# A change to a kernel

A Trainium2 kernel in raw Bass. Each change is traced through the code before it is run; then its result is given, and at the end why.

## The inputs

From the reference program:

~~~python
kernel_name = 'mk_gnn_preln_d4_gnn_r8_d1b04e'
~~~

The reference program's inputs, by name, type and shape:

~~~text
x: float32 [6250, 96]
src: int32 [206250]
dst: int32 [206250]
edge_attr_32: float32 [206250, 32]
edge_attr_96: float32 [206250, 96]
L0_gnn_W1: float32 [96, 192]
L0_gnn_b1: float32 [192]
L0_gnn_W2: float32 [192, 96]
L0_gnn_b2: float32 [96]
L0_gnn_eps: float32 [1]
L1_gnn_We: float32 [32, 96]
L1_gnn_be: float32 [96]
L1_gnn_W1: float32 [96, 96]
L1_gnn_b1: float32 [96]
L1_gnn_W2: float32 [96, 96]
L1_gnn_b2: float32 [96]
L1_gnn_gamma: float32 [96]
L1_gnn_beta: float32 [96]
L2_gnn_W_in: float32 [96, 96]
L2_gnn_b_in: float32 [96]
L2_gnn_gcn_W: float32 [3, 96, 96]
L2_gnn_gcn_b: float32 [3, 96]
L2_gnn_W_out: float32 [96, 96]
L2_gnn_b_out: float32 [96]
L3_gnn_W: float32 [3, 96, 96]
L3_gnn_att_src: float32 [3, 4, 24]
L3_gnn_att_dst: float32 [3, 4, 24]
L3_gnn_bias: float32 [3, 96]
~~~

## The kernel

This version passes the check below. Parts that the changes do not touch are left out, as marked.

~~~python
import concourse.bass as bass
from concourse import mybir
from contextlib import ExitStack
def gnn_kernel(nc, x, src, dst, edge_attr_32, edge_attr_96, L0_W1, L0_b1, L0_W2, L0_b2, L0_eps,
               L1_We, L1_be, L1_W1, L1_b1, L1_W2, L1_b2, L1_gamma, L1_beta,
               L2_W_in, L2_b_in, L2_gcn_W, L2_gcn_b, L2_W_out, L2_b_out,
               L3_W, L3_att_src, L3_att_dst, L3_bias, out):
    f32, i32, bf16, f16 = mybir.dt.float32, mybir.dt.int32, mybir.dt.bfloat16, mybir.dt.float16
    ALU, ACT, AX = mybir.AluOpType, mybir.ActivationFunctionType, mybir.AxisListType
    DVE, PE, SP, ACTE = (mybir.EngineType.DVE, mybir.EngineType.PE, mybir.EngineType.SP,
                         mybir.EngineType.Activation)
    ds = bass.ds
    P = 128
    N, D = x.shape
    E = src.shape[0]
    DE = edge_attr_32.shape[1]
    LAYERS, HEADS, C = L3_att_src.shape
    WT = D + HEADS
    NB = -(-N // P)
    Q = 4
    NG = -(-NB // Q)
    NBP = NG * Q
    FULL = N // P
    REST = N - FULL * P
    U = 8
    BT = P // HEADS
    TILES = -(-(-(-E // P) + NB) // BT) * BT
    STEPS = -(-TILES // P) * P
# ... lines 29 to 34 left out
    BG = BT // U
# ... lines 36 to 43 left out
    KC = -(-STEPS // P)
# ... lines 45 to 50 left out
    WIDE = Q * P
# ... lines 52 to 55 left out
    ROWS_OF_STRIP = 2
    STRIPS = -(-NB // ROWS_OF_STRIP)
# ... lines 58 to 70 left out
    assert SORTED < LOCAL and (PADS + 1) * P * LOCAL < 1 << 26 and SORTED <= 1 << 11
    ctx = ExitStack()
    with ctx:
        def sb(name, shape, dt=f32):
            return ctx.enter_context(nc.sbuf_tensor("sb_" + name, shape, dt))
        def sem(name):
# ... lines 77 to 83 stand in the diff
        dst_rows = dram("dst_rows", [ET, P], i32)
        rel_rows = dram("rel_rows", [STEPS, P], bf16)
        src_cols = dram("src_cols", [P, SIXES * SIX * U], i32)
        bounds_kept = dram("bounds_kept", [P, NB * PARTS * D], bf16)
        X = sb("X", [P, NBP, D])
        H = sb("H", [P, NBP, D])
        ACC = sb("ACC", [P, NBP, WT])
# ... lines 91 to 99 left out
        HG = sb("HG", [P, 8 * U * P + 8 * U * WT])
# ... lines 101 to 109 left out
        iota_row = sb("iota_row", [P, P])
        iota_col = sb("iota_col", [P, 1])
        ident = sb("ident", [P, P])
        ones = sb("ones", [P, P])
        WTS = sb("WTS", [D, 11, D])
# ... lines 115 to 117 left out
        BCOL = sb("BCOL", [D, 3 + LAYERS - 1])
# ... lines 119 to 121 left out
        stat = sb("stat", [P, 2, NBP])
        epsp = sb("epsp", [P, 1])
        valid = sb("valid", [P, 1])
        plan = sb("plan", [P, 8])
        fronts_of = sb("fronts_of", [P, NBP])
# ... lines 127 to 131 left out
        H_flat = H[:, :, :].rearrange("p b d -> p (b d)")
        ACC_flat = ACC[:, :, :].rearrange("p b d -> p (b d)")
        G_flat = HG[:, 8 * U * P:8 * U * (P + WT)]
        HOT_flat = HG[:, 0:8 * U * P]
# ... lines 136 to 138 left out
        zT, hid = (a.rearrange("p (q a) -> p q a", q=2) for a in (
            EA_flat[:, 0:1024], G_flat[:, 8 * U * WT - 1024:8 * U * WT]))
        assert 4 * STEPS + P // BT * P <= 8 * U * P
# ... lines 142 to 147 stand in the diff
        TURNS, MADE = PARTS * D, PARTS * D + P
        assert MADE + D == 512 and NB * PARTS * D <= BATCHES * (3 * P + 1 + HEADS)
        assert RING * ROWS_OF_STRIP * WIDE // 2 <= 8 * U * WT - 1024 and NB * PARTS * D // 2 <= 7 * U * P
        parted = EA_flat[:, 1024:1024 + Q * D].rearrange("p (b d) -> p b d", d=D)
        fronts = [EA_flat[:, n * WIDE // 2:(n + 1) * WIDE // 2].bitcast(bf16)
# ... lines 153 to 197 left out
        ACCF = ACC[:, :, 0:D]
# ... lines 199 to 201 left out
        sums = [ctx.enter_context(nc.psum_tensor(f"sums{j}", [P, 2, 512], f32)) for j in range(2)]
        lane_tiles = sb("lane_tiles", [P, 3, KC])
        psA, psB, psC, psD = (ctx.enter_context(nc.psum_tensor(f"ps{c}", [P, 512], f32)) for c in "ABCD")
        def row(n):
            return ROWS[:, n:n + 1, :]
        R_L0B2, R_BE, R_L1B2, R_GAMMA, R_BETA, R_BIN, R_BOUT = range(7)
        R_GCNB, R_GATB, R_ASRC, R_ADST = 7, 7 + LAYERS, 7 + 2 * LAYERS, 7 + 3 * LAYERS
        W_L0A, W_L0B, W_L0C, W_L0D, W_L11, W_L12, W_IN, W_GCN, W_OUT = 0, 1, 2, 3, 4, 5, 6, 7, 10
        TURNED = [W_IN, W_GCN, W_GCN + 1, W_GCN + 2, W_OUT]
        x_in, dst_in, const_in, weights_in = sem("x_in"), sem("dst_in"), sem("const_in"), sem("weights_in")
        src_in, places_in, zeros_ready = sem("src_in"), sem("places_in"), sem("zeros_ready")
        filled, row_filled = sem("filled"), sem("row_filled")
        zeroed = [sem(f"zeroed{g}") for g in range(NG)]
        slots_ready, scattered, landed = sem("slots_ready"), [sem(f"scattered{n}") for n in range(2)], sem("landed")
        keys_sorted, keys_turned, due_ready = sem("keys_sorted"), sem("keys_turned"), sem("due_ready")
        parts_ready = sem("parts_ready")
        attr_in = [sem(f"attr_in_ring{n}") for n in range(RING0)]
        tiles_loaded, tiles_cast, tiles_turned = sem("tiles_loaded"), sem("tiles_cast"), sem("tiles_turned")
        cols_made, cols_stored, cols_in = sem("cols_made"), sem("cols_stored"), sem("cols_in")
        iota_done, consts_done = sem("iota_done"), sem("consts_done")
        setup_operand, setup_product = sem("setup_operand"), sem("setup_product")
        plan_ready = sem("plan_ready")
        rows_in, windows_in = sem("rows_in"), sem("windows_in")
        chain = sem("chain")
        var_ready, root_ready = sem("var_ready"), sem("root_ready")
# ... lines 227 to 232 stand in the diff
        cuts_product, cuts_copied = sem("cuts_product"), sem("cuts_copied")
        CUTS = [(q, c) for q in range(P // BT) for c in range(0, KC, 4)]
        rel_rows_made, rel_rows_stored = sem("rel_rows_made"), sem("rel_rows_stored")
        result_ready, out_done = sem("result_ready"), sem("out_done")
        NAMES = ["idx_ready", "attr_in0", "attr_in1", "hot_built", "rows_ready",
                 "seg_done", "acc_step", "ea_flipped", "ea_lifted", "ea_product", "summed",
                 "apart_made", "st_ready", "d_product", "row_in0", "row_in1",
# ... lines 240 to 246 stand in the diff
            "sums_made", "sums_taken", "front_made", "front_taken")} | {n: 1 for n in (
            "lifted", "taken", "hid_ready", "ea_lifted", "summed", "hot_built")} | {
# ... lines 249 to 254 left out
        ALL_STRIPS = NG * STRIPS
# ... lines 256 to 258 left out
            return len([j for j in range(before) if slot_of_strip(l, j) == slot])
        spread = {n: NG for n in ("sums_made", "sums_added", "sums_taken", "front_built")}
# ... lines 261 to 267 stand in the diff
        MOVES = {
            "sum_attr": segment,
            "sum_relu": gather | segment | attrs | {"ea_flipped": LOADS, "ea_lifted": LOADS,
                                                    "ea_product": 2 * LOADS, "summed": 2 * LOADS},
            "chase": chase,
            "attend": segment | {"idx_ready": BATCHES, "rows_ready": GROUPS // 2, "lane_step": LANE_STEPS * BATCHES,
                                 "lane_ask": LANE_ASKS * BATCHES, "lane_reply": LANE_ASKS * BATCHES,
                                 "exponent": 2 * BATCHES, "exp_made": 2 * BATCHES}
                      | {n: GROUPS for n in ("st_ready", "d_product")} | {f"row_in{n}": 16 * GROUPS // 4 for n in range(2)},
# ... lines 277 to 295 stand in the diff
        LATE_FLIP_AT, LATE_PRODUCT_AT = 18, 22
        def in_pairs(body):
            for g in range(NG):
                body(g, g % 2)
        GATHERED = {name: [sem(f"gathered{slot}_{name}") for slot in range(SIX if kind != "attend" else 2)]
                    for name, kind in PLAN if "idx_ready" in MOVES[kind]}
        class Stage:
            def __init__(self, name):
                n = [a for a, _ in PLAN].index(name)
                self.base = {s: START.get(s, 0) + sum(MOVES[k].get(s, 0) for _, k in PLAN[:n]) for s in NAMES}
                self.gathered = GATHERED.get(name)
                self.end = {s: self.base[s] + MOVES[PLAN[n][1]].get(s, 0) for s in NAMES}
        def freed(t, slots):
            return t.base["seg_done"] - slots
        def places(ring, k, n, engine):
            row, top = (32, RING0 * U - 1) if ring is ring0 else (0, RING1 * U - 1)
# ... lines 312 to 322 left out
        def blocks_in(g):
            return NB - Q * g if g == NG - 1 else Q
        BANKS = [(psA, psB, psC, psD), (sums[0][:, 0], sums[0][:, 1], sums[1][:, 0], sums[1][:, 1])]
        block = ctx.enter_context(nc.Block())
        @block.sync
        def _(sp):
# ... lines 329 to 331 left out
            sp.dma_start(dst_rows[ET - 1:ET, P - REM:P], dst[E - REM:E].unsqueeze(0)).then_inc(rows_in, 16)
# ... lines 333 to 337 left out
            sp.dma_start(X[:, 0:FULL, :], x[0:FULL * P, :].rearrange("(b p) d -> p b d", p=P)).then_inc(x_in, 16)
            sp.wait_ge(consts_done, 2)
            sp.dma_start(X[0:REST, FULL, :], x[FULL * P:N, :]).then_inc(x_in, 16)
# ... lines 341 to 344 left out
            for n, m in [(R_GCNB, L2_gcn_b), (R_GATB, L3_bias),
                         (R_ASRC, L3_att_src.rearrange("l h c -> l (h c)")),
                         (R_ADST, L3_att_dst.rearrange("l h c -> l (h c)"))]:
                sp.dma_start(ROWS[:, n:n + LAYERS, :], m.partition_broadcast(P)).then_inc(const_in, 16)
            sp.dma_start(epsp[:, :], L0_eps.partition_broadcast(P)).then_inc(const_in, 16)
            with nc.allow_non_contiguous_dma(reason="three short columns"):
                sp.dma_start(BCOL[:, 0:2], L0_b1.rearrange("(q d) -> d q", q=2)).then_inc(const_in, 16)
                sp.dma_start(BCOL[:, 2:3], L1_b1.rearrange("(d a) -> d a", a=1)).then_inc(const_in, 16)
                sp.dma_start(BCOL[:, 3:3 + LAYERS - 1], L3_bias[0:LAYERS - 1, :].rearrange("l d -> d l")).then_inc(const_in, 16)
            sp.dma_start(WTS[:, W_L0A:W_L0B + 1, :], L0_W1.rearrange("k (q n) -> k q n", q=2)).then_inc(weights_in, 16)
            sp.dma_start(WTS[:, W_L0C:W_L0D + 1, :], L0_W2.rearrange("(q k) n -> k q n", q=2)).then_inc(weights_in, 16)
            sp.dma_start(WTS[:, W_L11, :], L1_W1).then_inc(weights_in, 16)
            sp.dma_start(WTS[:, W_L12, :], L1_W2).then_inc(weights_in, 16)
            sp.dma_start(WTS[:, W_IN, :], L2_W_in).then_inc(weights_in, 16)
            sp.dma_start(WTS[:, W_GCN:W_GCN + LAYERS, :], L2_gcn_W.rearrange("l a b -> a l b")).then_inc(weights_in, 16)
            sp.dma_start(WTS[:, W_OUT, :], L2_W_out).then_inc(weights_in, 16)
# ... lines 361 to 371 stand in the diff
                    sp.wait_ge(SEM["taken"], g + (t.base["taken"] + 1))
                    sp.dma_start(by_block[:, ds(Q * g, Q), :], of[:, ds(Q * g, Q), :]).then_inc(table_stored, 16)
# ... lines 374 to 402 left out
            def chase_strips(t):
                def load(b, columns):
                    for k in range(STRIPS):
                        n = min(ROWS_OF_STRIP, NB - ROWS_OF_STRIP * k)
                        sp.wait_ge(SEM["strip_read"], STRIPS * b + (t.base["strip_read"] + k + 1 - CHASE_RING))
                        sp.dma_start(chase_ring[:, k % CHASE_RING, 0:n, 0:columns],
                                     counts[ds(b, 1), :, ROWS_OF_STRIP * k:ROWS_OF_STRIP * k + n, 0:columns].squeeze(0))\
                          .then_inc(SEM[f"strip_in{k % CHASE_RING}"], 16)
                sp.wait_ge(due_ready, 2)
                with sp.Fori(0, NG // 2) as pair:
                    for half in range(2):
                        sp.wait_ge(landed, nc.sync.value_load(due[0:1, ds(2 * pair + half, 1)], min_val=1, max_val=LANDINGS))
# ... lines 415 to 420 stand in the diff
                    of = min(ROWS_OF_STRIP, NB - ROWS_OF_STRIP * k)
                    columns = WIDE if n else 2 * P
                    sp.wait_ge(SEM["strip_read"], t.base["strip_read"] + j + 1 - RING)
                    sp.dma_start(ring[:, slot_of_strip(l, j), 0:of, 0:columns],
                                 counts[group_of(n), :, ROWS_OF_STRIP * k:ROWS_OF_STRIP * k + of, 0:columns])\
# ... lines 426 to 440 left out
            sp.wait_ge(rel_rows_stored, 16)
            sp.wait_ge(table_ready, 1)
# ... lines 443 to 451 stand in the diff
            sp.wait_ge(SEM["taken"], Stage("gcn").base["taken"] + 1)
            for l in range(LAYERS):
                load_strips(Stage(f"flow{l}"), l)
            for l in range(LAYERS):
                store_groups(Stage(f"gat{l}"), gat_table, ACC)
                load_rows(Stage(f"attend{l}"), l)
            sp.wait_ge(rel_rows_stored, 16)
            for n, (at, count) in enumerate(PIECES[:-1]):
                sp.wait_ge(result_ready, n + 1)
                sp.dma_start(out[at * P:(at + count) * P, :].rearrange("(b p) d -> p b d", p=P),
                             X[:, at:at + count, :]).then_inc(out_done, 16)
            sp.wait_ge(result_ready, len(PIECES))
            sp.dma_start(out[FULL * P:N, :], X[0:REST, FULL, :]).then_inc(out_done, 16)
            sp.wait_ge(out_done, 16 * len(PIECES))
        @block.gpsimd
        def _(pool):
# ... lines 468 to 509 left out
            def stored(n):
                pool.wait_ge(table_stored, STORED[n])
# ... lines 512 to 516 left out
            for n in range(LANDINGS):
# ... lines 518 to 523 left out
                for f in range(n, SORTED, P):
                    pool.indirect_dma_start(every_count, bass.IndirectOffsetOnAxis(ap=slot_of[:, f:f + 1], axis=0),
                                            tally[:, f:f + 1], None).then_inc(scattered[n % 2], 16)
# ... lines 527 to 536 stand in the diff
            act.wait_ge(zeros_ready, 1)
            FILL = [NG - 1, *range(NG - 1)]
            def tell_filled(n):
                act.wait_ge(zeroed[FILL[n]], 16)
                act.sem_inc(filled, 1)
            for n, g in enumerate(FILL):
                width = WIDE if g < NG - 1 else 2 * P
                act.dma_start(counts[g, :, 0:NB, 0:width],
                              zeros[:, 0:width].unsqueeze(1).broadcast_to([P, NB, width])).then_inc(zeroed[g], 16)
# ... lines 546 to 550 left out
            def root(to, of):
                roots[0] += 1
                act.wait_ge(var_ready, roots[0])
                nc.scalar.activation(to, of, ACT.Sqrt).then_inc(root_ready, 1)
            def lift(t, bias=None):
                how = {} if bias is None else {"bias": BCOL[:, bias:bias + 1]}
                def copy(g, half):
                    act.wait_ge(SEM["flipped"], g + (t.base["flipped"] + 1))
                    act.wait_ge(SEM["made"], g + (t.base["made"] - 1))
                    nc.scalar.activation(zT[0:D, half, :], psA[0:D, :], ACT.Copy if bias is None else ACT.Relu, **how)\
                      .then_inc(SEM["lifted"], 1)
                in_pairs(copy)
            def lift_mlp(t, halves, bias):
                def copy(g, half):
                    act.wait_ge(SEM["flipped"], g + (t.base["flipped"] + 1))
                    nc.scalar.activation(zT[0:D, half, :], psA[0:D, :], ACT.Copy).then_inc(SEM["lifted"], 1)
                    for q in range(halves):
                        act.wait_ge(SEM["hid_product"], halves * g + (t.base["hid_product"] + q + 1))
                        nc.scalar.activation(hid[0:D, q, :], (psB, psC)[q][0:D, :], ACT.Relu,
                                             bias=BCOL[:, bias + q:bias + q + 1]).then_inc(SEM["hid_ready"], 1)
                in_pairs(copy)
            for n, (q, c) in enumerate(CUTS):
                act.wait_ge(cuts_product, n + 1)
                to = CUT[:, 4 * c + q:min(4 * (c + 4), BATCHES):4, 0:P]
                nc.scalar.activation(to, (psA, psB, psC, psD)[n % 4][:, 0:to.shape[1] * P].rearrange("p (b e) -> p b e", e=P),
                                     ACT.Copy, scale=-BIG).then_inc(cuts_copied, 1)
            def hot_of(t, to, k, n, slots, place=0):
                act.wait_ge(SEM["seg_done"], n + (freed(t, slots) + 1))
                act.wait_ge(SEM["hot_built"], n + t.base["hot_built"])
                for c in range(U):
                    last = nc.scalar.activation(apart[place][:, c, :], iota_row[:, :], ACT.Abs,
                                                bias=REL_neg[place][:, ds(k + c, 1)])
# ... lines 583 to 598 left out
            act.dma_start(src_cols, src_turned[:, 0:SIXES * SIX * U]).then_inc(cols_stored, 16)
            act.wait_ge(cols_stored, 16)
# ... lines 601 to 608 stand in the diff
                half %= 2
                nc.scalar.activation(EA[:, half, U * DE:U * DE + 2 * P], psA[:, 0:2 * P], ACT.Copy)\
                  .then_inc(SEM["ea_lifted"], 1)
            def relu(slot, at):
                act.wait_ge(SEM["summed"], at)
                rows = ring1[:, ds(U * slot, U), :]
                nc.scalar.activation(rows, rows, ACT.Relu).then_inc(SEM["rows_ready"], 1)
# ... lines 616 to 633 left out
            for l in range(LAYERS):
                t = Stage(f"flow{l}")
                for n in range(NG):
                    g, banks = group_of(n), BANKS[(n + l) % 2]
# ... lines 638 to 684 left out
        def _(pe):
# ... lines 686 to 688 left out
            given = [0]
# ... lines 690 to 732 left out
            for n, (q, c) in enumerate(CUTS):
                if n >= 4:
                    pe.wait_ge(cuts_copied, n - 3)
                width = min(4, KC - c) * P
# ... lines 737 to 758 left out
            def mlp_stage(t, z, halves, w1, w2):
                def hidden(g, half):
                    pe.wait_ge(SEM["lifted"], g + (t.base["lifted"] + 1))
                    pe.wait_ge(SEM["hid_ready"], halves * g + t.base["hid_ready"])
                    for h in range(halves):
                        nc.tensor.matmul((psB, psC)[h][0:D, :], WTS[:, w1 + h, :], zT[0:D, half, :],
                                         start=True, stop=True).then_inc(SEM["hid_product"], 1)
                def product(g):
                    pe.wait_ge(SEM["hid_ready"], halves * g + (t.base["hid_ready"] + halves))
                    pe.wait_ge(SEM["taken"], g + t.base["taken"])
                    for q in range(Q):
                        for h in range(halves):
                            last = nc.tensor.matmul(psD[:, q * D:(q + 1) * D], hid[0:D, h, q * P:(q + 1) * P],
                                                    WTS[:, w2 + h, :], start=(h == 0), stop=(h == halves - 1))
                    last.then_inc(SEM["made"], 1)
                flip_blocks(t, z, 0)
                for g in range(NG):
                    hidden(g, g % 2)
                    if g + 1 < NG:
                        flip_blocks(t, z, g + 1)
                    product(g)
            def segment_group(t, it, unroll, n, hot, slot, width):
                bank = sums[n % 2]
# ... lines 782 to 800 left out
            def chase_stage(t):
                def total(n, half, columns):
                    pe.wait_ge(SEM["sums_taken"], n + (t.base["sums_taken"] - 1))
                    for k in range(STRIPS):
                        slot = k % CHASE_RING
                        pe.wait_ge(SEM[f"strip_in{slot}"], 16 * STRIPS // CHASE_RING * n
                                   + (t.base[f"strip_in{slot}"] + 16 * (k // CHASE_RING + 1)))
                        for r in range(min(ROWS_OF_STRIP, NB - ROWS_OF_STRIP * k)):
                            s = ROWS_OF_STRIP * k + r
                            for q, bank in enumerate(banks_of[half][0:columns // P]):
                                last = nc.tensor.matmul(bank[:, 0:PARTS * D], chase_ring[:, slot, r, q * P:(q + 1) * P],
                                                        row_parts[:, s, :, :].rearrange("p t d -> p (t d)"),
                                                        start=(s == 0), stop=(s == NB - 1))
# ... lines 814 to 833 stand in the diff
                pe.wait_ge(SEM["lifted"], t.base["lifted"] + n - 1)
                for q in range(blocks_in(g)):
                    last = nc.tensor.transpose(banks[q][0:D, TURNS:MADE], H[:, Q * g + q, 0:D], ident[:, :])
                last.then_inc(SEM["flipped"], 1)
            def product_of_sums(t, l, n, w):
                g, banks = group_of(n), BANKS[(n + l) % 2]
                pe.wait_ge(SEM["lifted"], t.base["lifted"] + n + 1)
                pe.wait_ge(SEM["taken"], t.base["taken"] + n - 1)
# ... lines 842 to 844 left out
                last.then_inc(SEM["made"], 1)
            def flow_stage(l, t, before):
                parts = parts_of[l % 2]
                weights = (W_GCN + l + 1, W_OUT)[l == LAYERS - 1]
                def strip(j, banks, fronts_follow):
# ... lines 850 to 857 left out
                    last.then_inc(SEM["strip_read"], 1)
                def add_fronts(n, banks):
                    pe.wait_ge(SEM["front_built"], t.base["front_built"] + n + 1)
                    for q, bank in enumerate(banks):
                        last = nc.tensor.matmul(bank[:, 0:PARTS * D], fronts[(n + l) % 2][:, q, :],
                                                front_parts.rearrange("p t d -> p (t d)"), start=False, stop=True)
                    last.then_inc(SEM["sums_made"], 1)
# ... lines 865 to 878 left out
                pe.wait_ge(SEM["strip_read"], t.base["strip_read"] + STRIPS)
                pe.sem_inc(SEM["virtual_made"], 1)
                for n in range(1, NG):
                    banks = BANKS[(n + l) % 2]
                    flip_at, product_at = (FLIP_AT, PRODUCT_AT) if n > 1 else (LATE_FLIP_AT, LATE_PRODUCT_AT)
                    pe.wait_ge(SEM["sums_taken"], t.base["sums_taken"] + n - 1)
                    pe.wait_ge(SEM["taken"], t.base["taken"] + n - 1)
                    for k in range(STRIPS):
# ... lines 887 to 891 left out
                        if n == 1 and k == STRIPS // 2:
                            pe.wait_ge(SEM["virtual_ready"], t.base["virtual_ready"] + 1)
# ... lines 894 to 899 left out
            tile_sums(Stage("L0"), D + 1)
            pe.wait_ge(SEM["acc_step"], Stage("L0").end["acc_step"])
            pe.wait_ge(tiles_cast, 1)
            for c in range(KC):
                last = nc.tensor.transpose(sums[c // 8][:, c // 4 % 2, c % 4 * P:(c % 4 + 1) * P],
                                           src_turning[:, c * P:(c + 1) * P], ident[:, :])
# ... lines 906 to 913 stand in the diff
                pe.wait_ge(SEM[f"attr_in{half}"], attr_at)
                pe.wait_ge(SEM["ea_lifted"], t.base["ea_lifted"] + g0)
                for q in range(2):
                    last = nc.tensor.transpose(psA[:, q * P:(q + 1) * P], EA[:, half, q * P:(q + 1) * P], ident[:, :])
# ... lines 918 to 940 left out
            pe.wait_ge(SEM["taken"], Stage("gcn").end["taken"])
# ... lines 942 to 945 left out
            for l in range(LAYERS):
                dense_stage(Stage(f"gat{l}"), ACC if l else H, WG[:, l, :], WT + HEADS)
                t2 = Stage(f"attend{l}")
                def logits(it, n):
# ... lines 950 to 952 left out
                    bank, at = (psA, psB)[n // BG % 2], n % BG * U * part
# ... lines 954 to 1008 left out
        def _(dve):
            done = [0]
            v = nc.vector
            def link(ins):
                done[0] += 1
                ins.then_inc(chain, 1)
                dve.wait_ge(chain, done[0])
# ... lines 1016 to 1200 left out
            def root(ins):
                roots[0] += 1
                ins.then_inc(var_ready, 1)
                dve.wait_ge(root_ready, roots[0])
            def over_blocks(vec):
                return vec.broadcast_to([P, NBP, D])
            def over_features(col):
                return col.unsqueeze(2).broadcast_to([P, NBP, D])
            def normalise(part=slice(0, NBP), count=NBP):
                x_of, h_of, squares = X[:, part, :], H[:, part, :], ACC[:, part, 0:D]
                mean, deviation = stat[:, 0, part], stat[:, 1, part]
                each = lambda col: col.unsqueeze(2).broadcast_to([P, count, D])
                link(v.tensor_reduce(mean, x_of, AX.X, ALU.add))
                link(v.tensor_scalar(mean, mean, 1.0 / D, None, ALU.mult))
                link(v.tensor_tensor(h_of, x_of, each(mean), ALU.subtract))
                link(v.tensor_tensor(squares, h_of, h_of, ALU.mult))
                link(v.tensor_reduce(mean, squares, AX.X, ALU.add))
                root(v.tensor_scalar(mean, mean, 1.0 / D, LN_EPS, ALU.mult, ALU.add))
                link(v.reciprocal(mean, deviation))
                link(v.scalar_tensor_tensor(h_of, h_of, 0.0, each(mean), ALU.max, ALU.mult))
# ... lines 1221 to 1315 left out
            def take(t, use, banks=(psD, psC), prepare=None, width=D):
                def use_group(g, half):
                    dve.wait_ge(SEM["made"], g + (t.base["made"] + 1))
                    use(g, banks[half][:, 0:Q * width].rearrange("p (b d) -> p b d", b=Q)).then_inc(SEM["taken"], 1)
                def prepare_group(g):
                    ins = prepare(g)
                    ins.then_inc(SEM["prepared"], 1)
                if not prepare:
                    v.memset(plan[:, 7:8], 0.0).then_inc(SEM["prepared"], NG)
                    in_pairs(use_group)
                else:
                    for g in range(AHEAD):
                        prepare_group(g)
                    for g in range(NG):
                        if g + AHEAD < NG:
                            prepare_group(g + AHEAD)
                        use_group(g, g % 2)
                dve.wait_ge(SEM["taken"], t.end["taken"])
            banks_of = [(sums[0][:, 0], sums[0][:, 1], sums[1][:, 0], sums[1][:, 1]), (psA, psB, psC, psD)]
# ... lines 1335 to 1345 stand in the diff
                    for q in range(blocks_of):
                        last = v.tensor_reduce(parted[:, q, :], whole(banks_of[half][q]), AX.X, ALU.add)
                    last.then_inc(SEM["sums_added"], 1)
# ... lines 1349 to 1361 stand in the diff
                dve.wait_ge(SEM["sums_made"], t.end["sums_made"])
                link(v.tensor_reduce(front_sums, whole(banks_of[0][1]), AX.X, ALU.add))
                for n in range(PARTS - 1):
                    link(v.tensor_copy(front_parts[:, n, :], front_sums))
                    link(v.tensor_tensor(front_sums, front_sums, front_parts[:, n, :], ALU.subtract))
# ... lines 1367 to 1381 stand in the diff
                    g = group_of(n)
                    v.tensor_tensor(fronts[(n + l) % 2], iota_row[:, :].unsqueeze(1).broadcast_to([P, Q, P]),
                                    fronts_of[:, Q * g:Q * g + Q].unsqueeze(2).broadcast_to([P, Q, P]), ALU.is_equal)\
                     .then_inc(SEM["front_built"], 1)
                def use(n):
                    g, banks = group_of(n), BANKS[(n + l) % 2]
# ... lines 1388 to 1393 left out
                    v.tensor_tensor(to, to, parted[:, 0:blocks_in(g), :], ALU.add).then_inc(SEM["sums_taken"], 1)
                    dve.wait_ge(SEM["sums_taken"], t.base["sums_taken"] + n + 1)
                def hop(n):
                    g = group_of(n)
                    count = blocks_in(g)
                    part = slice(Q * g, Q * g + count)
                    into, agg = H[:, part, :], ACC[:, part, 0:D]
                    v.tensor_tensor(agg, agg, dinv[:, part].unsqueeze(2).broadcast_to([P, count, D]), ALU.mult)\
                     .then_inc(SEM["hop_step"], 1)
                    dve.wait_ge(SEM["hop_step"], t.base["hop_step"] + 2 * n + 1)
                    v.tensor_tensor(agg, agg, row(R_GCNB + l).broadcast_to([P, count, D]), ALU.add)\
                     .then_inc(SEM["hop_step"], 1)
                    dve.wait_ge(SEM["hop_step"], t.base["hop_step"] + 2 * n + 2)
                    v.scalar_tensor_tensor(into, agg, 0.0, into, ALU.max, ALU.add).then_inc(SEM["prepared"], 1)
                def split(n):
                    g = group_of(n)
                    count = blocks_in(g)
# ... lines 1411 to 1413 left out
                    v.tensor_tensor(rest, ACC[:, part, 0:D], parts[:, part, 0, :], ALU.subtract).then_inc(SEM["part_step"], 1)
                    dve.wait_ge(SEM["part_step"], t.base["part_step"] + 2 * n + 1)
                    v.tensor_copy(parts[:, part, 1, :], rest).then_inc(SEM["part_step"], 1)
# ... lines 1417 to 1420 left out
                def give_out(n):
                    g = group_of(n)
                    count = blocks_in(g)
# ... lines 1424 to 1439 left out
                v.tensor_copy(front_parts[:, PARTS - 1, :], front_sums).then_inc(SEM["virtual_ready"], 1)
# ... lines 1441 to 1468 left out
                n = min(512, KC * P - c)
                last = v.tensor_copy(src_turned[:, c:c + n], sums[c // 1024][:, c // 512 % 2, 0:n])
# ... lines 1471 to 1490 stand in the diff
                for q in range(2):
                    dve.wait_ge(SEM["ea_product"], 2 * g + (t1.base["ea_product"] + q + 1))
                    rows = ring1[:, ds(U * at + 4 * q, 4), :]
                    v.tensor_tensor(rows, rows, (psB, psC)[q][:, 0:4 * D].rearrange("p (k d) -> p k d", k=4), ALU.add)\
# ... lines 1495 to 1507 left out
            v.tensor_reduce(hot0, by_feature, AX.X, ALU.add).then_inc(feature_sums, 1)
# ... lines 1509 to 1513 left out
            v.tensor_reduce(hot1, ACC[:, 0:NB, 0:D].rearrange("p b d -> p d b"), AX.X, ALU.add).then_inc(feature_sums, 1)
# ... lines 1515 to 1527 left out
            def part_step(ins, g, n):
                ins.then_inc(SEM["part_step"], 1)
                dve.wait_ge(SEM["part_step"], PARTED * g + (t.base["part_step"] + n))
            def split(g, p):
                part, rest = slice(Q * g, Q * g + blocks_in(g)), parted[:, 0:blocks_in(g), :]
                row = ACC[:, part, 0:D]
# ... lines 1534 to 1545 left out
            for l in range(LAYERS):
# ... lines 1547 to 1557 left out
                def sources(it, half):
                    v.tensor_copy(NOW[:, half, 0:BT], IDX[:, ds(2 * BT * it + BT * half, BT)])\
                     .then_inc(SEM["idx_ready"], 1)
                for half in range(2):
                    sources(0, half)
                for s in range(PARTS):
# ... lines 1564 to 1570 stand in the diff
                t = Stage(f"attend{l}")
                leaky = lambda to, of: v.scalar_tensor_tensor(to, of, SLOPE, of, ALU.mult, ALU.max)
                run, scan, diag = LW[:, 0, 0:P], LW[:, 1, 0:P], LW[:, 2, :]
# ... lines 1574 to 1589 left out
                def turned(it, n):
# ... lines 1591 to 1593 left out
                    v.tensor_scalar(ST[n % 2], row_now[:, n % 4, :].rearrange("p (k e) -> p k e", k=U),
                                    iota_col[:, 0:1], None, ALU.is_equal).then_inc(SEM["st_ready"], 1)
# ... lines 1596 to 1758 left out
~~~

## The check

Each version is built for the chip and then run in the instruction-level simulator with its race detector on. The run must end, and the outputs must be finite and agree with the reference within bounds. A version can fail by a data race, a semaphore race, a deadlock, NaN or inf, wrong values, a read of memory that it has not written, or a refusal by the build. The simulator fills memory that was never written with NaN and refuses most reads of bytes that still belong to an earlier tile. The race detector takes semaphore waits and drains, with what follows from them, as order. Queue order serves between TensorE's matmuls and transposes, except in the row-tile case below; on another engine it does not order a compute instruction's write after an earlier compute instruction's read, whatever the distance. It also counts as data races, when nothing orders them, two engines on one PSUM bank and 32-partition quadrant, reads included; two matmuls from different row tiles of one tiling mode into one bank and quadrant; and two Pool instructions in which different Q7 cores both read or both write the same 16 partitions, the cores being counted from each operand's start partition. A wait on an engine's compute instruction covers its earlier compute instructions. Most reads of SBUF or PSUM bytes last written under another tensor's name are refused, padding included.

## Change 1, to the kernel above

~~~diff
--- before.py
+++ after.py
@@ -77,7 +77,7 @@
             return ctx.enter_context(nc.semaphore(name))
         def dram(name, shape, dt):
             return nc.dram_tensor(name, shape, dt, kind="Internal").ap()
-        table = dram("feature_table", [NBP * P, D], f32)
+        table = dram("feature_table", [NB * P, D], f32)
         gat_table = dram("attention_table", [NBP * P, WT], f32)
         counts = dram("edge_counts", [PADS + 1, P, SRCS, WIDE], f16)
         src_rows = dram("src_rows", [ET, P], i32)
@@ -142,6 +142,12 @@
         ring = G_flat[:, 0:RING * ROWS_OF_STRIP * WIDE // 2].bitcast(f16)\
                      .rearrange("p (r s n) -> p r s n", r=RING, s=ROWS_OF_STRIP)
         chase_ring = ring[:, 0:CHASE_RING, :, :]
+        given = [HOT_flat[:, 6 * U * P + n * Q * D:6 * U * P + (n + 1) * Q * D].rearrange("p (b d) -> p b d", d=D)
+                 for n in range(2)]
+        hidden = [hid, G_flat[:, 0:1024].rearrange("p (q a) -> p q a", q=2)]
+        early_fronts = [H_flat[:, g * WIDE // 2:(g + 1) * WIDE // 2].bitcast(bf16).rearrange("p (q n) -> p q n", q=Q)
+                        for g in range(NG)]
+        assert NG * WIDE // 2 <= 2 * STEPS and WIDE // 2 <= Q * D
         row_parts = HOT_flat[:, 0:NB * PARTS * D // 2].bitcast(bf16).rearrange("p (s t d) -> p s t d", s=NB, t=PARTS)
         bounds_lent = BOUNDS[:, 0:NB * PARTS * D]
         parts_of = [row_parts, bounds_lent.rearrange("p (s t d) -> p s t d", s=NB, t=PARTS)]
@@ -227,6 +233,8 @@
         table_ready, table_stored = sem("table_ready"), sem("table_stored")
         feature_sums, feature_totals = sem("feature_sums"), sem("feature_totals")
         heads_in = sem("heads_in")
+        features_kept = sem("features_kept")
+        features_stored = [sem(f"features_stored{n}") for n in range(2)]
         bounds_saved, bounds_back = sem("bounds_saved"), sem("bounds_back")
         idx_seen = sem("idx_seen")
         rel_ready = sem("rel_ready")
@@ -240,7 +248,7 @@
                  "lane_step", "lane_ask", "lane_reply", "exponent", "exp_made",
                  "strip_read", "sums_made", "sums_added", "sums_taken", "front_built", "front_made", "front_taken", "virtual_ready",
                  "virtual_made",
-                 "prepared", "flipped", "lifted", "hid_product", "hid_ready", "made", "taken", "hop_step", "part_step", "parts_made"]
+                 "prepared", "flipped", "lifted", "hid_product", "hid_ready", "made", "taken", "hop_step", "part_step", "parts_made", "rows_given"]
         NAMES += [f"strip_in{n}" for n in range(RING)]
         SEM = {n: sem(n) for n in NAMES}
         START = {"seg_done": 8, "acc_step": 2 * U, "flipped": 2, "made": 2, "strip_read": RING} | {n: 2 for n in (
@@ -261,7 +269,8 @@
         spread |= {"virtual_made": 1, "virtual_ready": 1, "strip_read": NG * STRIPS}
         spreads = [spread | {f"strip_in{s}": 16 * strips_in_slot(l, s, ALL_STRIPS) for s in range(RING)} for l in range(LAYERS)]
         chase = {n: NG for n in ("sums_made", "sums_added", "sums_taken", "front_built", "front_made", "front_taken")}
-        chase |= {"virtual_ready": 1, "strip_read": NG * STRIPS}
+        chase |= {n: NG for n in ("flipped", "lifted", "made", "taken", "rows_given")}
+        chase |= {"virtual_ready": 1, "strip_read": NG * STRIPS, "hid_product": 2 * NG, "hid_ready": 2 * NG}
         chase |= {f"strip_in{s}": 16 * NG * STRIPS // CHASE_RING for s in range(CHASE_RING)}
         attrs = {"attr_in0": LOADS // 2 * 16, "attr_in1": (LOADS // 2 + 1) * 16, "rows_ready": LOADS}
         dense = {n: NG for n in ("prepared", "flipped", "lifted", "made", "taken")}
@@ -277,19 +286,19 @@
             "dense": dense,
             "split": dense | {"part_step": PARTED * NG},
             "mlp1": dense | {"hid_product": NG, "hid_ready": NG},
-            "mlp2": dense | {"hid_product": 2 * NG, "hid_ready": 2 * NG},
         }
         for l in range(LAYERS):
             MOVES[f"flow{l}"] = spreads[l] | dense | {"hop_step": 2 * NG} \
                                 | ({"part_step": 2 * NG, "parts_made": NG} if l < LAYERS - 1 else {})
-        PLAN = [("L0", "sum_attr"), ("L0sum", "chase"), ("L0mlp", "mlp2"), ("L1", "sum_relu"),
+        PLAN = [("L0", "sum_attr"), ("L0sum", "chase"), ("L1", "sum_relu"),
                 ("L1mlp", "mlp1"), ("in", "dense"), ("gcn", "split")]
         for l in range(LAYERS):
             PLAN += [(f"flow{l}", f"flow{l}")]
         for l in range(LAYERS):
             PLAN += [(f"gat{l}", "dense"), (f"attend{l}", "attend")]
-        STORED = [16] + [16 + 16 * NG * (n + 1) for n in range(LAYERS)]
+        STORED = [16 * NG * (n + 1) for n in range(LAYERS)]
         AHEAD = 3
+        DOWN = [NG - 1 - i for i in range(NG)]
         PIECES = [(0, 16), (16, 16), (32, FULL - 32), (FULL, 1)]
         assert FULL + 1 == NB
         FLIP_AT, PRODUCT_AT = 11, 16
@@ -361,11 +370,6 @@
             sp.dma_start(WG[:, :, 0:D], L3_W.rearrange("l a b -> a l b")).then_inc(weights_in, 16)
             for r in range(P // DE):
                 sp.dma_start(WE[r * DE:(r + 1) * DE, r, :], L1_We).then_inc(weights_in, 16)
-            tables = [0]
-            def store_table(to, of):
-                tables[0] += 1
-                sp.wait_ge(table_ready, tables[0])
-                sp.dma_start(to.rearrange("(b p) d -> p b d", p=P), of).then_inc(table_stored, 16)
             def store_groups(t, to, of):
                 by_block = to.rearrange("(b p) d -> p b d", p=P)
                 with sp.Fori(0, NG) as g:
@@ -415,6 +419,11 @@
                         load(2 * pair + half, WIDE)
                 sp.wait_ge(landed, LANDINGS)
                 load(NG - 1, 2 * P)
+                by_block = table.rearrange("(b p) d -> p b d", p=P)
+                for i, g in enumerate(DOWN):
+                    sp.wait_ge(SEM["rows_given"], t.base["rows_given"] + i + 1)
+                    sp.dma_start(by_block[:, Q * g:Q * g + blocks_in(g), :], given[i % 2][:, 0:blocks_in(g), :])\
+                      .then_inc(features_stored[i % 2], 16)
             def load_strips(t, l):
                 for j in range(ALL_STRIPS):
                     n, k = j // STRIPS, j % STRIPS
@@ -443,9 +452,8 @@
             load_tiles(Stage("L0"), edge_attr_96)
             sp.wait_ge(SEM["seg_done"], Stage("L0").end["seg_done"])
             chase_strips(Stage("L0sum"))
-            tables[0] += 1
-            store_table(table, ACCF)
-            sp.wait_ge(table_stored, STORED[0])
+            for n in range(2):
+                sp.wait_ge(features_stored[n], 16 * len(DOWN[n::2]))
             load_attrs(Stage("L1"), edge_attr_32)
             sp.wait_ge(cuts_copied, len(CUTS))
             sp.dma_start(bounds_kept, bounds_lent).then_inc(bounds_saved, 16)
@@ -527,10 +535,11 @@
                 if n:
                     landing(n - 1)
             landing(LANDINGS - 1)
-            stored(0)
+            for n in range(2):
+                pool.wait_ge(features_stored[n], 16 * len(DOWN[n::2]))
             sums_of(Stage("L1"))
             for l in range(LAYERS):
-                stored(1 + l)
+                stored(l)
                 attention_rows(Stage(f"attend{l}"))
         @block.scalar
         def _(act):
@@ -601,8 +610,36 @@
             act.wait_ge(landed, LANDINGS)
             act.dma_start(cols_now, src_cols).then_inc(cols_in, 16)
             act.wait_ge(const_in, 15 * 16)
-            lift_mlp(Stage("L0mlp"), 2, 0)
-            root(stat[:, 1, :], stat[:, 0, :])
+            t = Stage("L0sum")
+            def lift_group(i):
+                width, turned = P * blocks_in(DOWN[i]), BANKS[i % 2][1]
+                act.wait_ge(SEM["flipped"], t.base["flipped"] + i + 1)
+                if i >= 2:
+                    act.wait_ge(SEM["hid_product"], t.base["hid_product"] + 2 * (i - 1))
+                nc.scalar.activation(zT[0:D, i % 2, 0:width], turned[0:D, 0:width], ACT.Copy).then_inc(SEM["lifted"], 1)
+            def finish_group(i):
+                part = slice(Q * DOWN[i], Q * DOWN[i] + blocks_in(DOWN[i]))
+                root(stat[:, 1, part], stat[:, 0, part])
+            def keep_group(i):
+                part = slice(Q * DOWN[i], Q * DOWN[i] + blocks_in(DOWN[i]))
+                act.wait_ge(SEM["rows_given"], t.base["rows_given"] + i + 1)
+                nc.scalar.activation(ACC[:, part, 0:D], H[:, part, :], ACT.Copy).then_inc(features_kept, 1)
+            lift_group(0)
+            for i in range(NG):
+                width = P * blocks_in(DOWN[i])
+                act.wait_ge(SEM["made"], t.base["made"] + i - 1)
+                for h in range(2):
+                    act.wait_ge(SEM["hid_product"], t.base["hid_product"] + 2 * i + h + 1)
+                    nc.scalar.activation(hidden[i % 2][0:D, h, 0:width], BANKS[i % 2][2 + h][0:D, 0:width], ACT.Relu,
+                                         bias=BCOL[:, h:h + 1]).then_inc(SEM["hid_ready"], 1)
+                if i:
+                    finish_group(i - 1)
+                if i + 1 < NG:
+                    lift_group(i + 1)
+                if i:
+                    keep_group(i - 1)
+            finish_group(NG - 1)
+            keep_group(NG - 1)
             t = Stage("L1")
             def lift_attrs(half, at):
                 act.wait_ge(SEM["ea_flipped"], at)
@@ -814,20 +851,54 @@
                         last.then_inc(SEM["strip_read"], 1)
                     pe.wait_ge(SEM["strip_read"], STRIPS * n + (t.base["strip_read"] + STRIPS))
                     pe.sem_inc(SEM["sums_made"], 1)
-                def add_fronts(g, half):
-                    pe.wait_ge(SEM["front_built"], g + (t.base["front_built"] + 1))
-                    pe.wait_ge(SEM["front_taken"], g + (t.base["front_taken"] - 1))
-                    for q in range(Q):
+                def add_fronts(i):
+                    g, bank = DOWN[i], BANKS[i % 2][0]
+                    pe.wait_ge(SEM["front_taken"], t.base["front_taken"] + i - 1)
+                    for q in range(blocks_in(g)):
                         for n in range(PARTS):
-                            last = nc.tensor.matmul((psC, psD)[half][:, q * D:(q + 1) * D], fronts[half][:, q, :],
+                            last = nc.tensor.matmul(bank[:, q * D:(q + 1) * D], early_fronts[g][:, q, :],
                                                     front_parts[:, n, :], start=(n == 0), stop=(n == PARTS - 1))
                     last.then_inc(SEM["front_made"], 1)
+                def turn_group(i):
+                    g, bank = DOWN[i], BANKS[i % 2][1]
+                    pe.wait_ge(SEM["front_taken"], t.base["front_taken"] + i + 1)
+                    pe.wait_ge(SEM["taken"], t.base["taken"] + i - 1)
+                    for q in range(blocks_in(g)):
+                        last = nc.tensor.transpose(bank[0:D, q * P:(q + 1) * P], ACC[:, Q * g + q, 0:D], ident[:, :])
+                    last.then_inc(SEM["flipped"], 1)
+                def hidden_group(i):
+                    width = P * blocks_in(DOWN[i])
+                    pe.wait_ge(SEM["lifted"], t.base["lifted"] + i + 1)
+                    if i >= 2:
+                        pe.wait_ge(SEM["hid_ready"], t.base["hid_ready"] + 2 * (i - 1))
+                    for h in range(2):
+                        nc.tensor.matmul(BANKS[i % 2][2 + h][0:D, 0:width], WTS[:, W_L0A + h, :], zT[0:D, i % 2, 0:width],
+                                         start=True, stop=True).then_inc(SEM["hid_product"], 1)
+                def product_group(i):
+                    pe.wait_ge(SEM["hid_ready"], t.base["hid_ready"] + 2 * i + 2)
+                    for q in range(blocks_in(DOWN[i])):
+                        for h in range(2):
+                            last = nc.tensor.matmul(BANKS[i % 2][1][:, q * D:(q + 1) * D],
+                                                    hidden[i % 2][0:D, h, q * P:(q + 1) * P], WTS[:, W_L0C + h, :],
+                                                    start=(h == 0), stop=(h == 1))
+                    last.then_inc(SEM["made"], 1)
                 with pe.Fori(0, NG // 2) as pair:
                     for half in range(2):
                         total(2 * pair + half, half, WIDE)
                 total(NG - 1, 0, 2 * P)
+                pe.wait_ge(SEM["front_built"], t.base["front_built"] + NG)
                 pe.wait_ge(SEM["virtual_ready"], t.base["virtual_ready"] + 1)
-                in_pairs(add_fronts)
+                pe.wait_ge(SEM["sums_taken"], t.end["sums_taken"])
+                add_fronts(0)
+                add_fronts(1)
+                turn_group(0)
+                for i in range(NG):
+                    hidden_group(i)
+                    if i + 2 < NG:
+                        add_fronts(i + 2)
+                    if i + 1 < NG:
+                        turn_group(i + 1)
+                    product_group(i)
             def flip_sums(t, l, n):
                 g, banks = group_of(n), BANKS[(n + l) % 2]
                 pe.wait_ge(SEM["prepared"], t.base["prepared"] + n + 1)
@@ -906,8 +977,7 @@
             last.then_inc(tiles_turned, 1)
             pe.wait_ge(cols_made, 1)
             chase_stage(Stage("L0sum"))
-            pe.wait_ge(SEM["front_taken"], Stage("L0sum").end["front_taken"])
-            mlp_stage(Stage("L0mlp"), ACC, 2, W_L0A, W_L0C)
+            pe.wait_ge(SEM["taken"], Stage("L0sum").end["taken"])
             t = Stage("L1")
             def attr_product(half, attr_at, g1, g0):
                 half %= 2
@@ -1335,11 +1405,6 @@
             def whole(bank):
                 return bank[:, 0:PARTS * D].rearrange("p (t d) -> p d t", t=PARTS)
             def chase_sums(t):
-                def build(g, half):
-                    dve.wait_ge(SEM["front_made"], g + (t.base["front_made"] - 1))
-                    v.tensor_tensor(fronts[half], iota_row[:, :].unsqueeze(1).broadcast_to([P, Q, P]),
-                                    fronts_of[:, ds(Q * g, Q)].unsqueeze(2).broadcast_to([P, Q, P]), ALU.is_equal)\
-                     .then_inc(SEM["front_built"], 1)
                 def use(n, half, blocks_of=Q):
                     dve.wait_ge(SEM["sums_made"], n + (t.base["sums_made"] + 1))
                     dve.wait_ge(SEM["sums_taken"], n + t.base["sums_taken"])
@@ -1349,13 +1414,17 @@
                     dve.wait_ge(SEM["sums_added"], n + (t.base["sums_added"] + 1))
                     to = ACC[:, ds(Q * n, blocks_of), 0:D]
                     v.tensor_tensor(to, to, parted[:, 0:blocks_of, :], ALU.add).then_inc(SEM["sums_taken"], 1)
-                def add_front(g, half, blocks_of=Q):
-                    dve.wait_ge(SEM["front_made"], g + (t.base["front_made"] + 1))
-                    to = ACC[:, ds(Q * g, blocks_of), 0:D]
-                    v.tensor_tensor(to, to, (psC, psD)[half][:, 0:blocks_of * D].rearrange("p (b d) -> p b d", d=D), ALU.add)\
+                def add_front(i):
+                    g = DOWN[i]
+                    count = blocks_in(g)
+                    dve.wait_ge(SEM["front_made"], t.base["front_made"] + i + 1)
+                    to = ACC[:, Q * g:Q * g + count, 0:D]
+                    v.tensor_tensor(to, to, BANKS[i % 2][0][:, 0:count * D].rearrange("p (b d) -> p b d", d=D), ALU.add)\
                      .then_inc(SEM["front_taken"], 1)
-                build(0, 0)
-                build(1, 1)
+                for g in range(NG):
+                    v.tensor_tensor(early_fronts[g], iota_row[:, :].unsqueeze(1).broadcast_to([P, Q, P]),
+                                    fronts_of[:, Q * g:Q * g + Q].unsqueeze(2).broadcast_to([P, Q, P]), ALU.is_equal)\
+                     .then_inc(SEM["front_built"], 1)
                 with dve.Fori(0, NG // 2) as pair:
                     for half in range(2):
                         use(2 * pair + half, half)
@@ -1367,15 +1436,24 @@
                 v.tensor_copy(front_parts[:, PARTS - 1, :], front_sums).then_inc(SEM["virtual_ready"], 1)
                 use(NG - 1, 0, 1)
                 dve.wait_ge(SEM["sums_taken"], t.end["sums_taken"])
-                with dve.Fori(0, NG // 2 - 1) as pair:
-                    for half in range(2):
-                        add_front(2 * pair + half, half)
-                        build(2 * pair + (half + 2), half)
-                add_front(NG - 3, 0)
-                build(NG - 1, 0)
-                add_front(NG - 2, 1)
-                add_front(NG - 1, 0, 1)
-                dve.wait_ge(SEM["front_taken"], t.end["front_taken"])
+                dve.wait_ge(cols_stored, 16)
+                add_front(0)
+                add_front(1)
+                for i, g in enumerate(DOWN):
+                    count = blocks_in(g)
+                    part = slice(Q * g, Q * g + count)
+                    if i + 2 < NG:
+                        add_front(i + 2)
+                    dve.wait_ge(SEM["made"], t.base["made"] + i + 1)
+                    v.tensor_tensor(X[:, part, :], BANKS[i % 2][1][:, 0:count * D].rearrange("p (b d) -> p b d", d=D),
+                                    X[:, part, :], ALU.add).then_inc(SEM["taken"], 1)
+                    dve.wait_ge(SEM["taken"], t.base["taken"] + i + 1)
+                    normalise(part, count)
+                    if i >= 2:
+                        dve.wait_ge(features_stored[i % 2], 16 * (i // 2))
+                    v.tensor_tensor(given[i % 2][:, 0:count, :], H[:, part, :], row(R_BE).broadcast_to([P, count, D]), ALU.add)\
+                     .then_inc(SEM["rows_given"], 1)
+                dve.wait_ge(features_kept, NG)
             def flow_sums(l, t, before):
                 def front(n):
                     dve.wait_ge(SEM["sums_made"], t.base["sums_made"] + n - 1)
@@ -1471,20 +1549,12 @@
             last.then_inc(cols_made, 1)
             dve.wait_ge(filled, NG)
             chase_sums(Stage("L0sum"))
-            take(Stage("L0mlp"), lambda g, p: v.tensor_tensor(X[:, ds(Q * g, Q), :], p, X[:, ds(Q * g, Q), :], ALU.add),
-                 banks=(psD, psD))
-            dve.wait_ge(cols_stored, 16)
-            normalise()
             t1 = Stage("L1")
             def sources(six, half):
                 v.tensor_copy(NOW[:, half, 0:SIX * U], cols_now[:, ds(SIX * U * six, SIX * U)]).then_inc(SEM["idx_ready"], 1)
-            link(v.tensor_tensor(ACCF, H[:, :, :], over_blocks(row(R_BE)), ALU.add))
-            v.memset(plan[:, 7:8], 0.0).then_inc(table_ready, 1)
             dve.wait_ge(cols_in, 16)
             sources(0, 0)
             sources(1, 1)
-            dve.wait_ge(table_stored, STORED[0])
-            link(v.tensor_copy(ACCF, H[:, :, :]))
             v.tensor_scalar(REL_neg[1], REL[:, 0:TILES], -1.0, None, ALU.mult).then_inc(rel_ready, 1)
             def add_product(g, nth, slot, at):
                 dve.wait_ge(t1.gathered[slot], 16 * U * nth + (16 * (U if not isinstance(g, int) or g < LOADS - 1 else LAST_LOAD)))
@@ -1564,7 +1634,7 @@
                     link(v.tensor_copy(DDP[:, :, s, :], DD[:, :, :]))
                     if s < PARTS - 1:
                         link(v.tensor_tensor(DD[:, :, :], DD[:, :, :], DDP[:, :, s, :], ALU.subtract))
-                dve.wait_ge(table_stored, STORED[1 + l])
+                dve.wait_ge(table_stored, STORED[l])
                 v.tensor_scalar(REL_neg[1], REL[:, 0:TILES], -1.0, None, ALU.mult).then_inc(rel_ready, 1)
                 link(v.memset(ACC[:, :, :], 0.0))
                 link(v.memset(lone[:, :], -BIG))
~~~

### Trace

1. The hunks, in order.
- `table` shrinks from `NBP * P` to `NB * P` rows.
- New views: `given` (HOT_flat, two buffers at 6*U*P), `hidden` (`hid` and G_flat 0:1024), `early_fronts` (H_flat, one per group), with an assert.
- New semaphores: `features_kept`, `features_stored[2]` and `rows_given`.
- `chase` gains flipped, lifted, made, taken, rows_given, hid_product and hid_ready; `mlp2` and stage L0mlp go. `STORED` loses its 16; `DOWN` is added.
- SP: `store_table` goes, and per-group stores from `given` come in.
- Pool waits on `features_stored`; `stored(l)` replaces `stored(1 + l)`.
- ACT: `lift_mlp` and one root become lift, hidden, finish and keep per group.
- PE: fronts, transposes, hidden and product run per group in BANKS.
- DVE: fronts are built at once; X is added, normalised and written to `given` per group. The old L0 tail goes, and so does its `table_stored` wait.

2. Sizes. `MADE + D == 512` gives PARTS*D + D = 384, and the name edge_attr_96 suggests D = 96, PARTS = 3. `use(NG - 1, 0, 1)` and the NG//2 pairs give a last group of one block and an odd NG. A front takes WIDE//2 = 256 words, a group of H 384 words. The kernel's own line `WIDE // 2 <= Q * D` then holds. The two `given` buffers take words 6144 to 6912 of HOT's 8192.

3. Semaphore bookkeeping. Each group gives one flipped, lifted, made, taken, front_made, front_taken, front_built and rows_given, and two hid_product and hid_ready. MOVES says the same. `prepared` leaves the stage, and nothing in it increments that now. `table_stored` is now raised only by `store_groups`, 16*NG per layer, so `STORED[l]` = 16*NG*(l+1) matches. `sp.wait_ge(table_ready, 1)` stands before load_tiles. The old store waited for 2 after `tables[0] += 1`, so one earlier increment exists besides the removed one. Closed.

4. Can PE, ACT and DVE deadlock? At trip 0 PE does add_fronts(0) and (1), then turn_group(0), which needs front_taken base+1. DVE runs add_front(0) and (1) first. ACT lifts 0, PE does hidden_group(0), add_fronts(2) (front_taken base+1) and turn_group(1) (front_taken base+2, taken base+0), all met. ACT's two Relu give hid_ready base+2, and product_group(0) raises made. DVE needs front_made base+3 and made base+1; both come.
At a middle trip i ACT does hidden(i) before `finish_group(i - 1)`, and hidden(i) needs lifted i+1, given one trip earlier. DVE's normalise(i-1) waits for that root, and needs only made(i-1) and front_made i+2 beforehand. `lift_group(i + 1)` needs turn_group(i+1), which needs taken base+i from DVE trip i-1. That comes before the root there. `keep_group(i - 1)` needs rows_given, which needs only the store of i-3. On the last trip the guards skip, and ACT ends with finish and keep of NG-1. No cycle.

5. PSUM banks. Could add_fronts(0) into psA meet DVE still reducing it? PE waits for `sums_taken` end, and each add follows `sums_added`. front_sums from sums[0][1] is read before virtual_ready, which PE waits on. Bank [0]: add_fronts(i) waits for front_taken base+i-1, so i-2 is read. Bank [1]: transpose(i), ACT copy, product(i) after hid_ready 2i+2, DVE read, then transpose(i+2) after taken base+i+1. Banks [2] and [3]: hidden(i) waits for hid_ready base+2(i-1). Each has one owner at a time.

6. `start=(n == 0)` for each q in one bank: the Trainium skill's page on PSUM says the clear covers bits of the whole bank, not data. Each q's accumulation ends before the next opens, so finished sums stay.

7. zT and hidden. lift(i) waits for hid_product base+2(i-1), so PE has read zT of i-2. hidden[i%2] is written after made base+i-1, so product(i-2) is over. Does hidden[1] overlap chase_ring slots 0 and 1? Yes, but its first write follows hid_product(1), issued after all totals, and each loaded strip was waited for there. The `hid` end of G_flat is outside ring by the printed assert.

8. early_fronts against normalise. At group g the H write starts at word 384g. Fronts g-2 and up are read already, because `add_front(i + 2)` waits for front_made. Unread fronts end at 256(g-2), below 384g. At g = 1 the write 384:768 hits fronts 1 and 2, both read. Write after write on DVE is ordered through PE's wait for front_built.

9. Are the first early_fronts writes, made before `cols_stored`, over live data? The old code waited for `cols_stored` before normalise wrote H, so src_turned may be in H. The assert limits fronts to 2 * STEPS, which looks like a dead part, but the placement lines are left out. cols_now is loaded after `landed` while the old normalise wrote H with no wait on cols_in, so cols_now is not in H. The wait stands before the first normalise write.

10. ACC, X and H. DVE squares in ACC follow made(i), so PE's transpose is over. ACT's keep follows rows_given, after the linked squares; it reads H, and DVE ends on `features_kept, NG`. Blocks NB to NBP are now skipped: table reads cannot reach them, and X was already read there as an operand before, so it was initialised. Later uses of H and ACC padding are partly left out.

11. `given`. DVE at i waits for features_stored[i%2] >= 16*(i//2): i=2 and 3 give 16, i=4 gives 32. One DMA per semaphore is in flight, so no mixed count, the hazard the Trainium skill's page on DMA names. Row_parts overlap is dead by made. Pool and SP wait for all stores before gathers and attribute loads.

12. DVE no longer waits for the last two stores. Can L1 hot tiles overwrite `given` while they are read? Rings are guarded through Pool and SP. Hot slot 6 would need at least seven slots in L1; that call is left out. The offset 6*U*P fits six slots, like SIX. Not settled by printed lines. `given` ends at 6912, inside slot 6.

13. Row addresses. Stores use blocks_in, so they cover NB*P rows; edges name rows below N. Pad indices are set in omitted lines. `given` and `hidden` in PE are local names that do not reach chase_stage's `hidden`, which is the outer list.

14. Every printed hand-over closes. The riskiest new access is `given` in HOT, closed for reuse by the `features_stored` wait on DVE, and for L1 only as far as step 12 goes; early_fronts in H is next, closed by front_made. No certain fault is found, so a pass is forecast.

Verdict before the run: it passes the check (chance of passing: 75 in 100).

### Result

The version passed the check. It also gave the right result on a Trainium2 chip.

## Why change 1 passed

A near version failed with a semaphore race:

~~~text
SemaphoreRace: DVE (I-169664) waits for semaphore $157 table_stored >= 16, which can be met by SP (I-1128) (incremented it to 16) and also by SP (I-1130) (incremented it to 32): on hardware the wait may pass after either.
~~~

From that version to this one (the hunks that bear on the fault; 3 others are left out):

~~~diff
--- before.py
+++ after.py
@@ -235,4 +235,5 @@
         heads_in = sem("heads_in")
         features_kept = sem("features_kept")
+        features_stored = [sem(f"features_stored{n}") for n in range(2)]
         bounds_saved, bounds_back = sem("bounds_saved"), sem("bounds_back")
         idx_seen = sem("idx_seen")
@@ -423,5 +424,5 @@
                     sp.wait_ge(SEM["rows_given"], t.base["rows_given"] + i + 1)
                     sp.dma_start(by_block[:, Q * g:Q * g + blocks_in(g), :], given[i % 2][:, 0:blocks_in(g), :])\
-                      .then_inc(table_stored, 16)
+                      .then_inc(features_stored[i % 2], 16)
             def load_strips(t, l):
                 for j in range(ALL_STRIPS):
@@ -452,5 +453,6 @@
             sp.wait_ge(SEM["seg_done"], Stage("L0").end["seg_done"])
             chase_strips(Stage("L0sum"))
-            sp.wait_ge(table_stored, STORED[0])
+            for n in range(2):
+                sp.wait_ge(features_stored[n], 16 * len(DOWN[n::2]))
             load_attrs(Stage("L1"), edge_attr_32)
             sp.wait_ge(cuts_copied, len(CUTS))
@@ -534,8 +536,9 @@
                     landing(n - 1)
             landing(LANDINGS - 1)
-            stored(0)
+            for n in range(2):
+                pool.wait_ge(features_stored[n], 16 * len(DOWN[n::2]))
             sums_of(Stage("L1"))
             for l in range(LAYERS):
-                stored(1 + l)
+                stored(l)
                 attention_rows(Stage(f"attend{l}"))
         @block.scalar
@@ -1448,5 +1451,5 @@
                     normalise(part, count)
                     if i >= 2:
-                        dve.wait_ge(table_stored, 16 * (i - 1))
+                        dve.wait_ge(features_stored[i % 2], 16 * (i // 2))
                     v.tensor_tensor(given[i % 2][:, 0:count, :], H[:, part, :], row(R_BE).broadcast_to([P, count, D]), ALU.add)\
                      .then_inc(SEM["rows_given"], 1)
~~~

The place that could most easily break is the reuse of the two `given` buffers. SP stores group `DOWN[i]` from `given[i % 2]`, and DVE overwrites that buffer at i + 2. The passing version gives each buffer its own semaphore: `.then_inc(features_stored[i % 2], 16)`, with `dve.wait_ge(features_stored[i % 2], 16 * (i // 2))`. The store of i + 2 cannot be issued until `rows_given` reports DVE's write, which follows that wait, so only the earlier store can meet the wait.

The near version raised one `table_stored` for both and waited for `16 * (i - 1)`. At i = 2 that is 16, and by then the stores of i = 0 and i = 1 may both be in flight. The message says so: `table_stored >= 16` can be met by either of two SP instructions, likely those two stores. The rule comes from the message, and the Trainium skill's page on DMA states it too: where two DMAs in flight share one semaphore, a wait must not count only the earlier, since the increments of the later can fill the count of the earlier. On the chip that could let DVE overwrite `given[0]` during its store (not run).

SP and Pool wait for both full counts before the L1 loads and gathers.

The trace in hindsight. Step 11 decided it, with "One DMA per semaphore is in flight, so no mixed count". Step 7 says "Does hidden[1] overlap chase_ring slots 0 and 1? Yes"; each slot is ROWS_OF_STRIP * WIDE // 2 = 512 words, so that much is right, and its ordering holds. Step 10 says "Blocks NB to NBP are now skipped: table reads cannot reach them"; edge rows were in left-out lines, so that was a guess. Steps 9 and 12 also rested on left-out lines: where src_turned and cols_now lie, and when L1 reuses the words of `given`. The pass settles these doubts for the simulator's run; the chip's right result is one run.

To carry over. When a store is split into pieces from alternating buffers, check for each wait that every store on its semaphore which it does not count is issued after that wait, or after the increments it counts; a semaphore for each buffer, as here, is one way to get this.
